# Latent causal attention followed by a top-one routed mixture of experts

A Trainium2 kernel in raw Bass, and a series of changes to it. Each change is traced through the code, then its result is given.

The kernel gives each engine its own instruction stream and orders the streams with semaphores. `attention` first normalises and projects x to a latent, then runs 16 (batch, head group) rounds of 12 steps: PE puts scores in three PSUM banks, ScalarE takes exponentials into four `PR` buffers, GpSimd masks the diagonal steps, and PE multiplies by the values. Side work (row maxima, the next batch's queries, keys and values) passes through a ring of four PSUM banks; PE counts filled banks in `ring_ready`, and VectorE counts finished events in `ring_done`. `experts` then takes 39 slots of 128 rows: GpSimd gathers rows through `IDX`, PE runs the two layers of the slot's expert, and GpSimd scatters the result to `out`.

## The inputs

The reference program's inputs, by name, type and shape:

~~~text
L0_attn_x: float32 [4, 1024, 256]
L0_attn_Wc_down: float32 [256, 128]
L0_attn_Wq_up: float32 [128, 256]
L0_attn_Wkv_up: float32 [128, 32]
L0_attn_Wc_proj: float32 [256, 256]
L0_ffn_centroids: float32 [8, 256]
L0_ffn_ln_g: float32 [8, 256]
L0_ffn_ln_b: float32 [8, 256]
L0_ffn_W1: float32 [8, 256, 1024]
L0_ffn_b1: float32 [8, 1024]
L0_ffn_W2: float32 [8, 1024, 256]
L0_ffn_b2: float32 [8, 256]
~~~

## The kernel

This version passes the check below. Parts that the changes do not touch are left out, as marked.

~~~python
from contextlib import ExitStack
import concourse.bass as bass
import concourse.mybir as mybir
F32 = mybir.dt.float32
BF16 = mybir.dt.bfloat16
I32 = mybir.dt.int32
U32 = mybir.dt.uint32
ALU = mybir.AluOpType
ACT = mybir.ActivationFunctionType
AX = mybir.AxisListType.X
ds = bass.ds
P = 128
B, T, D = 4, 1024, 256
NTOK = B * T
NT = NTOK // P
TB = T // P
NH, HD = 16, 16
LAT = D // 2
GH = 4
NG = NH // GH
NQ = 512
QC = T // NQ
DC = D // P
EPS = 1e-5
SCALE = 1.0 / HD ** 0.5
LOWEST = -3.0e38
E, F = 8, 1024
FC = F // P
NPAR = 2 * DC + FC
NS = NT + E - 1
QPART = (0, 0, 0, 1, 1, 2)
KPART = (0, 1, 2, 0, 1, 0)
NR = len(QPART) * HD
KR = NR + 3
NB = B * NG
LATE = E - 2
QT = 4
RX = 4
OBT = 8
STEPS = [(c, j, max(0, j - c * (NQ // P)) * P) for c in range(QC) for j in range((c + 1) * (NQ // P))]
DIAG = [s for s, (c, j, off) in enumerate(STEPS) if j >= c * (NQ // P)]
LAST = len(STEPS) - 1
C0 = NQ // P - 1
PER = [max(1, NQ // (NQ - off) // 2 * 2) if NQ - off <= NQ // 2 else 1 for _, _, off in STEPS]
UNITS = [[tuple(range(h, h + per)) for h in range(0, GH, per)] for per in PER]
UNIT_AT = [sum(len(u) for u in UNITS[:s]) for s in range(len(STEPS) + 1)]
NU = UNIT_AT[-1]
RB = 4
RING = 4
STB = 3
SUMS = {0: (10,), 1: (11,), 3: (0,), 4: (1, 2), 5: (3,), 7: (4,), 8: (5,), 9: (6,), 10: (7,), 11: (8, 9)}
# ... lines 52 to 54 left out
BW = NQ // P
MS = GH * BW
# ... lines 57 to 66 left out
SETS = [max_units(c) for c in range(QC)]
MAXES = SETS[0] + SETS[1]
NM = len(MAXES)
SET_FIRST = [0, len(SETS[0])]
SET_LAST = [len(SETS[0]) - 1, NM - 1]
M_STEPS = 4
FIRST = ("k", "q00", "q01", "q10", "q11")
PIECES = {"q00": (0, 2), "q01": (0, 6), "k": (1, 3), "q10": (2, 2), "q11": (2, 6)}
ORDER = list(PIECES)
VALUES_AT = (1, 8)
KEPT = 2 * QC * HD
KEYS_AT = (1, 9)
def piece_no(b, name):
    return (b - 1) * len(ORDER) + ORDER.index(name)
def rows_of(name):
    return 2 * QC * HD if name == "k" else P
LEAD = 38
EARLY = 20
MIDDLE = 45
MLAT = 5
FIRST_MLAT = (4, 5)
# ... lines 88 to 114 left out
EVENTS, EVENT_AT = schedule()
TURN_AT = 3
CAST_BY_SCALAR = [EVENTS.index(("piece", 1, name)) for name in ("q00", "q01")]
LATE_AT = 4
PARTS_AT = 7
DONE = []
# ... lines 121 to 125 left out
DONE_AT = [DONE.index(event) + 1 for event in range(len(EVENTS))]
def beyond(t, start):
    return not isinstance(t, int) or t > start
def inside(t, end):
    return not isinstance(t, int) or t < end
def past(eng, sem, n):
    if beyond(n, 0):
        eng.wait_ge(sem, n)
def alone(eng, spare):
    eng.sem_inc(spare, 1)
def build(nc, x, Wc_down, Wq_up, Wkv_up, Wc_proj, centroids, ln_g, ln_b, W1, b1, W2, b2, out):
    nc.disable_value_cache = True
    with ExitStack() as ctx:
        sb = lambda name, shape, dt=F32: ctx.enter_context(nc.sbuf_tensor(name, shape, dt))
        sem = lambda name: ctx.enter_context(nc.semaphore(name))
        x1_rows = nc.dram_tensor("x1_rows", (NTOK, D), F32, kind="Internal").ap()
# ... lines 142 to 145 left out
        IDX = sb("IDX", [P, NS], I32)
        EX = sb("EX", [P, NS], I32)
# ... lines 148 to 152 left out
        Y = sb("Y", [P, NT * D])
        LT = sb("LT", [P, NTOK])
        LX = sb("LX", [P, NT, E])
# ... lines 156 to 159 left out
        PT = sb("PT", [P, NPAR, E])
# ... lines 161 to 163 left out
        G = thirds[0:E, 0:NPAR * P]
# ... lines 165 to 180 left out
def rows_in(LT, k):
    return LT[:, k * QT * D:(k + 1) * QT * D].rearrange("p (i d) -> p i d", d=D)
def attention(nc, eps, eps2, spare, xv, Wc_down, Wq_up, Wkv_up, Wc_proj, centroids, ident, identb, Y, W1s, w1_v, w1_in,
              W2s, w2_v, w2_in, LT, LX, Wpx, xr_in, x1_rows, causal, thirds, lg, G, params, masks, IDX, EX, PT):
    below, ones, ints, intp = masks
    with ExitStack() as ctx:
        sb = lambda name, shape, dt=F32: ctx.enter_context(nc.sbuf_tensor(name, shape, dt))
        sem = lambda name: ctx.enter_context(nc.semaphore(name))
        psum = lambda name, shape, dt=F32: ctx.enter_context(nc.psum_tensor(name, shape, dt))
# ... lines 190 to 192 left out
        Q = W2s[:, 0:4, :].rearrange("p e f -> p (e f)").bitcast(BF16)\
            .rearrange("p (g c h q) -> p g c h q", g=NG, c=QC, h=GH)
        room_kv = sb("room_kv", [P, 4 * NQ])
        K = [room_kv[:, k * T // 2:(k + 1) * T // 2].bitcast(BF16) for k in range(2)]
        V = [room_kv[:, T + k * 2 * TB * HD:T + (k + 1) * 2 * TB * HD].rearrange("p (j d u) -> p j d u", j=TB, u=2)
# ... lines 198 to 202 left out
        MP = [sb(f"MP{k}", [P, QC + 1, MS]) for k in range(2)]
        mx = sb("mx", [P, MS])
        mr = sb("mr", [P, 2, MS])
        NMX = [sb(f"NMX{c}", [P, 3, MS], BF16) for c in range(QC)]
        MT = [sb(f"MT{c}", [3 * MS, P], BF16) for c in range(QC)]
# ... lines 208 to 215 left out
        q_in = [sem(f"q_in{g}") for g in range(NG)]
        def parts(name):
            if name == "k":
                return [t[:, :] for t in (K1, K2, K3)]
            c = int(name[-1])
            return [t[:, int(name[1]), c * NQ:(c + 1) * NQ] for t in (T1, T2, T3)]
        def weights(name):
            half = 2 * int(name[1])
            return WqT[:, half:half + 2, :, :].rearrange("p g d h -> p (g d h)")
        def piece(pe, b, name, bank):
            if name == "k":
                for c in range(QC):
                    last = pe.matmul(bank[2 * c * HD:2 * (c + 1) * HD, :], Wkv[:, :],
                                     LT[:, b * T + c * NQ:b * T + (c + 1) * NQ], start=True, stop=True)
                return last
            c = int(name[-1])
            return pe.matmul(bank, weights(name), LT[:, b * T + c * NQ:b * T + (c + 1) * NQ], start=True, stop=True)
        def send_keys(sp, b, part):
            for r in range(len(KPART)):
                for c in range(QC):
                    if KPART[r] == part:
                        sp.dma_start(K[b % 2][r * HD:(r + 1) * HD, c * NQ:(c + 1) * NQ],
                                     (K1, K2, K3)[part][2 * c * HD:(2 * c + 1) * HD, :]).then_inc(k_in, 16)
        def send_queries(sp, g, part, chunks=range(QC)):
            half, quarter = divmod(g, 2)
            rows = slice(quarter * GH * HD, (quarter + 1) * GH * HD)
            for r in range(len(QPART)):
                for c in chunks:
                    if QPART[r] == part:
                        sp.dma_start(Q[r * HD:(r + 1) * HD, g, c, :, :].rearrange("d h q -> d (h q)"),
                                     (T1, T2, T3)[part][rows, half, c * NQ:(c + 1) * NQ]).then_inc(q_in[g], 16)
        bank = psum("bank", [P, 8, NQ])
        W = QT * D
        X = Y
        XN = [W1s[:, 0, (2 + k) * F:(3 + k) * F].rearrange("p (i d) -> p i d", i=QT) for k in range(2)]
        XT = [W1s[:, c, e * F:(e + 1) * F].rearrange("p (c t) -> p c t", c=DC) for c, e in ((1, 2), (1, 3), (0, 5), (0, 1), (1, 1))]
        Wd = W1s[:, 0, 4 * F:4 * F + DC * LAT].rearrange("p (c n) -> p c n", c=DC)
        LC = W1s[:, 0, 4 * F + D:4 * F + D + NQ]
        Cn = W1s[0:E, 0, 4 * F + D + NQ:5 * F]
        SD = sb("SD", [P, NT])
        CT = sb("CT", [P, DC, 2 * HD])
# ... lines 257 to 293 left out
        HT = QT - 1
# ... lines 295 to 302 left out
        def norm_sync(sp):
            for t in range(N1):
                sp.dma_start(X[:, t * W:(t + 1) * W].rearrange("p (i d) -> p i d", d=D),
                             xv[:, t * QT:(t + 1) * QT, :]).then_inc(x_in[t], 16)
                if t == 1:
                    sp.dma_start(Wd[:, :, :], Wc_down.rearrange("(c p) n -> p c n", p=P)).then_inc(w_in, 16)
                    sp.dma_start(Wq[:, :], Wq_up[:, :]).then_inc(w_in, 16)
                    sp.dma_start(Wkv[:, :], Wkv_up[:, :]).then_inc(w_in, 16)
                    sp.dma_start(Cn, centroids[:, :]).then_inc(c_in, 16)
            def made(name, part):
                sp.wait_ge((first1, first2, first3)[part], FIRST.index(name) + 1)
            sp.wait_ge(ones_set, 6)
            for name, part in (("k", 0), ("q00", 0), ("k", 1), ("q00", 1), ("k", 2), ("q00", 2), ("q01", 0), ("q01", 1), ("q01", 2)):
                made(name, part)
                if name == "k":
                    send_keys(sp, 0, part)
                else:
                    send_queries(sp, 0, part, (int(name[2]),))
        def norm_gpsimd(pool):
            pool.memset(ident[:, :], 0.0).then_inc(masks_made, 1)
            pool.memset(identb[:, :], 0.0).then_inc(masks_made, 1)
            pool.memset(causal[:, :], 0.0).then_inc(masks_made, 1)
            pool.wait_ge(masks_made, 3)
            for m in (ident, identb):
                pool.affine_select(out=m[:, :], in_=m[:, :], compare_op=ALU.not_equal, fill=1.0, base=0,
                                   pattern=[[-1, P]], channel_multiplier=1).then_inc(masks_made, 1)
            m = causal[:, NQ - P:NQ]
# ... lines 330 to 336 left out
            def third(name):
                i, _, rest = spot(name)
                pool.wait_ge(first2, i + 1)
                pool.tensor_tensor(parts(name)[2], rest, parts(name)[1], ALU.subtract).then_inc(first3, 1)
            def part(t):
                pool.wait_ge(rstd, t + 1)
                past(pool, xt_ready, t - 1)
# ... lines 344 to 372 left out
        def norm_vector(dve):
# ... lines 374 to 397 left out
            def remainder(name):
                i, bank, rest = spot(name)
                dve.wait_ge(first1, i + 1)
                dve.tensor_tensor(rest, bank, parts(name)[0], ALU.subtract).then_inc(first_left, 1)
                if name == "k":
                    dve.tensor_copy(R1[KEPT:2 * KEPT, :], bank).then_inc(v_copied, 1)
            def norm(t):
                dve.wait_ge(rstd, t + 1)
# ... lines 406 to 440 left out
        def down(pe, t):
            pe.wait_ge(xt_copied, t + 1)
            past(pe, lt_copied, t)
            for c in range(DC):
                mm = pe.matmul(ltp[t], Wd[:, c, :], XT[t % 5][:, c, :], start=c == 0, stop=c == DC - 1)
            mm.then_inc(lt_ready, 1)
# ... lines 447 to 462 left out
        def norm_tensor(pe):
            pe.wait_ge(masks_made, 6)
            for _ in range(3):
                pe.matmul(room[0][:, :], ident[:, :], causal[:, :], start=True, stop=True)
            pe.wait_ge(w_in, 48)
            def turn(t):
                past(pe, xt_copied, t - 1)
                for i in range(QT):
                    if i < HT:
                        pe.wait_ge(xn_dve, HT * t + i + 1)
                    else:
                        pe.wait_ge(xn_pool, (QT - HT) * t + i - HT + 1)
                    for c in range(DC):
                        last = pe.transpose(xtp[t % 2][:, c, i * P:(i + 1) * P], XN[t % 2][:, i, c * P:(c + 1) * P],
                                            ident[:, :])
                last.then_inc(xt_ready, 1)
            def first(name):
                i, bank, _ = spot(name)
                pe.wait_ge(wq_turned, 1)
                pe.wait_ge(lt_copied, QC)
                past(pe, first_left, i - 1)
                if i == FIRST.index("k") + 2:
                    pe.wait_ge(v_copied, 1)
                piece(pe, 0, name, bank).then_inc(first_ready, 1)
            def c_turn():
                pe.wait_ge(c_step, 3)
                for c in range(DC):
                    last = pe.transpose(lxp[0][:, c * E:(c + 1) * E], Cn[:, c * P:(c + 1) * P], ident[0:E, 0:E])
                last.then_inc(c_turned, 1)
            turn(0)
            turn(1)
            down(pe, 0)
            down(pe, 1)
            turn(2)
            first("k")
            first("q00")
            c_turn()
            down(pe, 2)
            turn(3)
            first("q01")
            down(pe, 3)
            x_parts(pe, 0)
            turn(4)
            first("q10")
            x_fold(pe, 0)
            down(pe, 4)
            turn(5)
            first("q11")
            x_parts(pe, 1)
            down(pe, 5)
            turn(6)
            x_fold(pe, 1)
            return lambda: turn(7)
        def norm_scalar(act):
            act.wait_ge(eps_set, 1)
            act.activation(root_eps[:, :], eps[:, :], ACT.Sqrt)
            def root(t, k):
                act.wait_ge(aggr, t + 1)
                act.activation(SD[:, t * QT:(t + 1) * QT], mv[k][:, :, 1], ACT.Sqrt, bias=eps[:, :]).then_inc(sd_ready, 1)
            def x_copy(b):
                act.wait_ge(lx_ready, b + 1)
                act.activation(LC, lxp[b], ACT.Copy).then_inc(lx_copied, 1)
            def latent(t, k):
                act.wait_ge(lt_ready, t + 1)
                act.activation(LT[:, t * (QT * P):(t + 1) * (QT * P)], ltp[t], ACT.Copy).then_inc(lt_copied, 1)
            def second(name):
                i, _, rest = spot(name)
                act.wait_ge(first_left, i + 1)
                act.activation(parts(name)[1], rest, ACT.Copy).then_inc(first2, 1)
            def turned(t):
                act.wait_ge(xt_ready, t + 1)
                act.activation(XT[t % 5][:, :, :], xtp[t % 2][:, :, :], ACT.Copy).then_inc(xt_copied, 1)
            def c_copy():
                act.wait_ge(folds, 1)
                act.wait_ge(c_turned, 1)
                act.activation(CT[:, :, 0:E], lxp[0][:, 0:DC * E].rearrange("p (c e) -> p c e", c=DC),
                               ACT.Copy).then_inc(c_copied, 1)
            def first(name):
                i, bank, _ = spot(name)
                act.wait_ge(first_ready, i + 1)
                act.activation(parts(name)[0], bank, ACT.Copy).then_inc(first1, 1)
            root(0, 0)
            root(1, 1)
# ... lines 546 to 581 left out
        PR = [W2s[:, 4 + k, :].rearrange("p (h q) -> p h q", h=GH) for k in range(RB - 1)]
        late = [W1s[:, c, LATE * F:E * F].rearrange("p (h q) -> p h q", h=GH) for c in range(DC)]
        PR.append(late[0])
        OS, DEN = [late[1][:, c, :] for c in range(QC)], [late[1][:, QC + c, :] for c in range(QC)]
        RC = [sb(f"RC{c}", [P, 2 * GH * NQ // P]) for c in range(QC)]
        den_rows = nc.dram_tensor("den_rows", (QC, 2 * GH, NQ), F32, kind="Internal").ap()
        YT = Y[:, :].rearrange("p (c t) -> p c t", c=DC)
        ST = [bank[:, k, :] for k in range(STB)]
        OB = bank[:, STB, :]
        ring = [bank[:, k, :] for k in (6, 7, 5, 4)]
        ring_ready = sem("ring_ready")
        ring_done = sem("ring_done")
        part1 = sem("part1")
        part2 = sem("part2")
        part3 = sem("part3")
        m_in = [[sem(f"m_in{g}_{c}") for c in range(QC)] for g in range(NG)]
        merged = sem("merged")
        m_step = sem("m_step")
        nmx_ready = sem("nmx_ready")
        st_ready = sem("st_ready")
        exp_done = sem("exp_done")
        masked = sem("masked")
# ... lines 604 to 613 left out
        NQD = NT // QT
        rows = [rows_in(LT, k) for k in range(RX)]
        YC = Y[:, :].rearrange("p (c t) -> p c t", c=DC)
# ... lines 617 to 630 left out
        ROOT = 5
        SOON = 4
        CHOSEN = (4 * QT, 6 * QT, NT)
# ... lines 634 to 636 left out
        TE = NT + 1
# ... lines 638 to 655 left out
        OH = carve(E * TE // 2).bitcast(BF16).rearrange("p (e t) -> p e t", e=E)
# ... lines 657 to 672 left out
        NQT = NT // OBT
        counts_q = Y[:, 0:OBT * P // 2].bitcast(BF16).rearrange("p (q t) -> p q t", t=OBT)
        counts_a = Y[:, NQ:NQ + OBT * NS // 2].bitcast(BF16).rearrange("p (a t) -> p a t", t=OBT)
        TQ = Y[:, 2 * NQ:2 * NQ + NT * P // 2].bitcast(BF16).rearrange("p (q t) -> p q t", t=NT)
        TA = Y[:, 6 * NQ:6 * NQ + NT * 3 * NS // 2].bitcast(BF16).rearrange("p (k a t) -> p k a t", k=3, t=NT)
# ... lines 678 to 715 left out
        MADE = 15
        def route_masks(pool):
            pool.memset(below[:, :], 1.0).then_inc(made, 1)
            pool.memset(ones[:, :], 1.0).then_inc(made, 1)
            pool.iota(ints[:, :], pattern=[[1, P]], base=0, channel_multiplier=0).then_inc(made, 1)
            pool.iota(intp[:, :], pattern=[[0, 1]], base=0, channel_multiplier=1).then_inc(made, 1)
            pool.wait_ge(made, 4)
            pool.affine_select(out=below[:, :], in_=below[:, :], compare_op=ALU.is_gt, fill=0.0, base=0,
                               pattern=[[1, P]], channel_multiplier=-1).then_inc(made, 1)
            pool.wait_ge(pj_ready, 2 * QT)
            pool.tensor_copy(counts_q, over(ints[:, :], [P, P, OBT], 2)).then_inc(made, 1)
            pool.memset(keep, 1.0).then_inc(made, 1)
            pool.memset(OH, 0.0).then_inc(made, 1)
            pool.tensor_copy(iota, ints[:, 0:2 * NT]).then_inc(made, 1)
            pool.tensor_scalar(first_slot, ints[:, 0:NT], float(P), None, ALU.mult).then_inc(made, 1)
            pool.tensor_scalar(prio, ints[:, 0:E], -1.0, float(E), ALU.mult, ALU.add).then_inc(made, 1)
            pool.tensor_scalar(part, intp[:, :], -1.0, float(P), ALU.mult, ALU.add).then_inc(made, 1)
            pool.tensor_scalar(backward, ints[:, 0:NT], -1.0, float(NT - 1), ALU.mult, ALU.add).then_inc(made, 1)
            pool.wait_ge(made, 13)
            pool.memset(keep[:, :, 0:1], 0.0).then_inc(made, 1)
            pool.tensor_scalar(counts_a, counts_q[:, 0:NS, :], float(P), None, ALU.mult).then_inc(made, 1)
        def route_tensor(pe, begin, end):
            pe.wait_ge(wp_step, 6)
# ... lines 739 to 808 left out
        def sort_tensor(pe):
# ... lines 810 to 813 left out
            last.then_inc(par_t, 1)
            pe.wait_ge(made, MADE)
            pe.wait_ge(oh_ready, len(CHOSEN))
            pe.matmul(tot, ones[:, :], OH, start=True, stop=True).then_inc(counts, 1)
            pe.matmul(pfx, below[:, :], OH[:, :, 1:TE], start=True, stop=True).then_inc(counts, 1)
            for t in range(NT):
                if t % OBT == 0:
# ... lines 821 to 827 left out
        def choose(dve, k):
            first, end = (0,) + CHOSEN[:k], CHOSEN[k]
            ts, width, n = slice(first[-1], end), end - first[-1], 4 * k
            dve.wait_ge(made, MADE)
            dve.wait_ge(lg_step, 2 * end // QT)
            dve.tensor_reduce(best[:, ts], lg[:, ts, :], AX, ALU.max).then_inc(rt, 1)
# ... lines 834 to 842 left out
        def sort_vector(dve):
# ... lines 844 to 867 left out
            for h in range(NQT):
# ... lines 869 to 873 left out
                dve.wait_ge(eq_ready, h + 1)
                dve.tensor_scalar(TA[:, 1, :, ts], TA[:, 0, :, ts], part, None, ALU.mult).then_inc(tables_ready, 1)
                dve.tensor_tensor(TA[:, 2, :, ts], TA[:, 0, :, ts], over(backward[:, ts], [P, NS, OBT], 1),
                                  ALU.mult).then_inc(tables_ready, 1)
# ... lines 878 to 886 left out
        def parts_sent(eng, b, name):
            if name == "k":
                eng.wait_ge(k_in, 16 * QC * len(QPART) * b)
            else:
                for g in (2 * int(name[1]), 2 * int(name[1]) + 1):
                    eng.wait_ge(q_in[g], 16 * QC * len(QPART) * b)
        @block.tensor
        def _(pe):
# ... lines 895 to 914 left out
            def event(k):
                kind, a, b = EVENTS[k]
                if k >= RING:
                    pe.wait_ge(ring_done, DONE_AT[k - RING])
                bank = ring[k % RING]
                if kind == "max":
# ... lines 921 to 941 left out
            def pv(n, s):
                c, j, off = STEPS[s]
                pe.wait_ge(exp_done, NU * n + UNIT_AT[s + 1])
                if s in DIAG:
                    pe.wait_ge(masked, len(DIAG) * n + DIAG.index(s) + 1)
                if j == 0:
                    pe.wait_ge(o_copied, QC * n + c)
                if s == 0 and n == 0:
                    pe.wait_ge(lx_done, B)
                if s == 0 and n % NG == 0:
                    pe.wait_ge(ring_done, DONE_AT[EVENTS.index(("values", n // NG, None))])
                for h in range(GH):
                    last = pe.matmul(OB[32 * h:32 * h + 32, off:NQ],
                                     V[n // NG % 2][:, j, :, :].rearrange("p d u -> p (d u)"),
                                     PR[(len(STEPS) * n + s) % RB][:, h, off:NQ], start=j == 0, stop=s in (C0, LAST))
                last.then_inc(pv_done, 1)
            last_turn = norm_tensor(pe)
            for k in range(EVENT_AT[0]):
                if k == 0:
                    pe.wait_ge(first_left, len(FIRST))
                if k == 1:
                    last_turn()
                if k == 2:
                    pe.wait_ge(lx_done, B - 2)
                if k == 3:
                    pe.wait_ge(lt_copied, N1 - 2)
                if k == LATE_AT:
                    down(pe, N1 - 2)
                if k == PARTS_AT:
                    pe.wait_ge(xt_copied, N1)
                    x_parts(pe, B - 2)
# ... lines 973 to 977 left out
            for n in range(NB):
                for s in range(len(STEPS)):
# ... lines 980 to 995 left out
                    if n == NB - 1 and s == TURN_AT:
                        pe.wait_ge(ring_done, len(DONE))
                        pe.wait_ge(wp_step, 4)
                        for c in range(DC):
# ... lines 1000 to 1010 left out
                    if n == NB - 1 and s > TURN_AT + 2 and s - TURN_AT - 3 < QT:
                        route_tensor(pe, s - TURN_AT - 3, s - TURN_AT - 2)
            for t in (LAST - 1, LAST):
                pv(NB - 1, t)
            route_tensor(pe, QT, NT)
            sort_tensor(pe)
        @block.scalar
        def _(act):
            def second(b, name):
                act.wait_ge(ring_done, DONE_AT[EVENTS.index(("piece", b, name))])
                parts_sent(act, b, name)
                act.activation(parts(name)[1], R1[0:rows_of(name), :], ACT.Copy).then_inc(part2, 1)
            def first_part(k):
                _, b, name = EVENTS[k]
                act.wait_ge(ring_ready, k + 1)
                parts_sent(act, b, name)
                act.activation(parts(name)[0], ring[k % RING][0:rows_of(name), :], ACT.Copy).then_inc(part1, 1)
            def out_copy(n, c):
                act.wait_ge(pv_done, len(STEPS) * n + (LAST if c else C0) + 1)
                past(act, o_out[c], 32 * n)
                act.activation(OS[c], OB[:, :], ACT.Copy).then_inc(o_copied, 1)
            latent, x_copy = norm_scalar(act)
            for n in range(NB):
                b, g = divmod(n, NG)
                for s, (c, j, off) in enumerate(STEPS):
                    t = len(STEPS) * n + s
                    if s == 2 and 0 < n < NB - 1:
                        out_copy(n - 1, 1)
                    for u in range(UNIT_AT[s], UNIT_AT[s + 1]):
                        heads = UNITS[s][u - UNIT_AT[s]]
                        act.wait_ge(st_ready, NU * n + u + 1)
                        if u == UNIT_AT[s] and t >= RB:
                            act.wait_ge(pv_done, t - RB + 1)
                        act.activation(PR[t % RB][:, heads[0]:heads[-1] + 1, off:NQ], unit_of(ST[(NU * n + u) % STB], s),
                                               ACT.Exp, scale=SCALE).then_inc(exp_done, 1)
                        for k in range(EVENT_AT[NU * n + u], EVENT_AT[NU * n + u + 1]):
                            if k in CAST_BY_SCALAR:
                                first_part(k)
                    if n == 0 and s == 0:
                        latent(N1 - 1, 1)
                    if n == 0 and s == 1:
                        x_copy(B - 1)
                    if s == C0 + 3 and n < NB - 1:
                        out_copy(n, 0)
                    for name in PIECES:
                        if (g, s - 1) == PIECES[name] and b < B - 1:
                            second(b + 1, name)
            out_copy(NB - 1, 1)
            route_scalar(act)
            sort_scalar(act)
        @block.vector
        def _(dve):
            def first_part(k, b, name):
                parts_sent(dve, b, name)
                dve.tensor_copy(parts(name)[0], ring[k % RING][0:rows_of(name), :]).then_inc(part1, 1)
            def residual(k):
                _, b, name = EVENTS[k]
                dve.wait_ge(part1, piece_no(b, name) + 1)
                dve.wait_ge(part3, piece_no(b, name))
                rows = rows_of(name)
                if name == "k":
                    dve.tensor_copy(R1[KEPT:KEPT + rows, :], ring[k % RING][0:rows, :]).then_inc(v_copied, 1)
                dve.tensor_tensor(R1[0:rows, :], ring[k % RING][0:rows, :], parts(name)[0], ALU.subtract)\
                   .then_inc(ring_done, 1)
            def values(k, b):
                v = ring[k % RING][:, 0:BW * KEPT].rearrange("p (i c u d) -> p c i u d", i=BW, c=QC, u=2)[:, :, :, 1, :]
                to = V[b % 2][:, :, :, 0].rearrange("p (c i) d -> p c i d", c=QC)
                past(dve, pv_done, len(STEPS) * NG * (b - 1))
                dve.tensor_copy(to, v).then_inc(ring_done, 1)
            def max_rows(k, r, c):
                b, g = divmod(r, NG)
                if r:
                    dve.wait_ge(m_in[(r - 1) % NG][c], 16 * ((r - 1) // NG + 1))
                dve.tensor_copy(MT[c][:, :], ring[k % RING][0:3 * MS, 0:P // 2].bitcast(BF16)).then_inc(ring_done, 1)
            def take_max(k, r, n):
                done = DONE_AT[k]
                chunks = MAXES[n]
                if n in SET_FIRST and r >= 2:
                    dve.wait_ge(nmx_ready, QC * (r - 2) + SET_FIRST.index(n) + 1)
                if any(chunk[-1] for chunk in chunks):
                    past(dve, ring_done, done - 2)
                at = 0
                for h, i, key, w, diag in chunks:
# ... lines 1094 to 1101 left out
                    at += w
                op.then_inc(ring_done, 1)
            def merge(k, r):
                dve.wait_ge(ring_done, DONE_AT[k])
                past(dve, nmx_ready, QC * r)
                dve.tensor_tensor(mx[:, :], MP[r % 2][:, 1, :], MP[r % 2][:, 2, :], ALU.max).then_inc(merged, 1)
# ... lines 1108 to 1110 left out
            def out_copy(n, c):
                dve.wait_ge(pv_done, len(STEPS) * n + (LAST if c else C0) + 1)
                dve.wait_ge(o_out[c], 32 * n)
                dve.tensor_copy(OS[c], OB[:, :]).then_inc(o_copied, 1)
# ... lines 1115 to 1147 left out
            for n in range(NB):
                for s in range(len(STEPS)):
# ... lines 1150 to 1159 left out
                    if n == NB - 1 and s == TURN_AT + 1:
                        dve.wait_ge(wp_turned, 1)
                        dve.tensor_copy(R1[:, :], ring[0]).then_inc(wp_step, 1)
                    if n == NB - 1 and s == TURN_AT + 3:
                        dve.wait_ge(wp_turned, 2)
# ... lines 1165 to 1171 left out
                        inverse(n, 0)
                    if s == 7 and n and n % 2 == 0:
                        inverse(n - 1, 1)
            route_vector(dve, 0, 1)
            inverse(NB - 1, 1)
            route_vector(dve, 1, NQD)
            sort_vector(dve)
        @block.gpsimd
        def _(pool):
            def third(b, name, left):
                pool.wait_ge(part2, piece_no(b, name) + 1)
                parts_sent(pool, b, name)
                _, p2, p3 = parts(name)
                pool.tensor_tensor(p3, left, p2, ALU.subtract).then_inc(part3, 1)
            def split_max(r, c):
                k = EVENTS.index(("max", r, SET_LAST[c]))
                pool.wait_ge(ring_done, DONE_AT[k])
                if r:
                    pool.wait_ge(ring_ready, EVENTS.index(("m", r - 1, c)) + 1)
                if c:
                    pool.wait_ge(merged, r + 1)
# ... lines 1193 to 1211 left out
            def splits(lo, hi):
                for k in range(lo, hi):
                    kind, r, n = EVENTS[k]
                    if kind == "max" and n in SET_LAST:
                        split_max(r, SET_LAST.index(n))
            norm_gpsimd(pool)
            splits(0, EVENT_AT[0])
            for n in range(NB):
                b, g = divmod(n, NG)
                for s in range(len(STEPS)):
                    t = len(STEPS) * n + s
                    if s in DIAG:
                        off = STEPS[s][2]
                        pool.wait_ge(exp_done, NU * n + UNIT_AT[s + 1])
                        alone(pool, spare)
                        p = PR[t % RB][:, :, off:off + P]
                        pool.affine_select(out=p, in_=p, compare_op=ALU.is_ge, fill=0.0, base=0,
                                           pattern=[[0, GH], [1, P]], channel_multiplier=-1).then_inc(masked, 1)
                    splits(EVENT_AT[NU * n + UNIT_AT[s]], EVENT_AT[NU * n + UNIT_AT[s + 1]])
                    for name in PIECES:
                        if (g, s - 2) == PIECES[name] and b < B - 1:
                            third(b + 1, name, R1[0:rows_of(name), :])
                    if s == 1 and n and n % 2 == 0:
                        normalise(n - 1, 0)
                    if s == LAST and n and n % 2 == 0:
                        normalise(n - 1, 1)
            normalise(NB - 1, 0)
            route_masks(pool)
            normalise(NB - 1, 1)
        @block.sync
        def _(sp):
            def keys(b):
                for part, made in enumerate((part1, part2, part3)):
                    sp.wait_ge(made, piece_no(b, "k") + 1)
                    send_keys(sp, b, part)
            def queries(b, g):
                for part, made in enumerate((part1, part2, part3)):
                    if b:
                        sp.wait_ge(made, piece_no(b, f"q{g // 2}1") + 1)
                    send_queries(sp, g, part)
            def send_max(r, c):
                b, g = divmod(r, NG)
                sp.wait_ge(ring_done, DONE_AT[EVENTS.index(("m", r, c))])
                sp.dma_start(Q[NR:NR + 3, g, c, :, :].rearrange("a h q -> a (h q)"), MT[c][:, :]).then_inc(m_in[g][c], 16)
            def send_out(n, c):
# ... lines 1257 to 1279 left out
            for n in range(NB):
                b, g = divmod(n, NG)
                for s in range(len(STEPS)):
                    if n == 0 and s in (5, 9):
                        queries(0, 2 if s == 5 else 3)
                    if s == 4 and n == 1:
                        sp.wait_ge(lt_copied, N1)
                        sp.wait_ge(first3, len(FIRST))
                        sp.wait_ge(lx_done, B)
                    if s == 4 and n == NB - 3:
                        sp.dma_start(Wpx[:, :, 0:D], Wc_proj.rearrange("(c p) n -> p c n", p=P)).then_inc(wp_in, 16)
                        for last in (("piece", B - 1, "q11"), ("values", B - 1, None)):
                            sp.wait_ge(ring_ready, EVENTS.index(last) + 1)
                        for g in range(NG):
                            sp.wait_ge(q_in[g], 16 * QC * len(QPART) * B)
# ... lines 1295 to 1329 left out
            for part in params:
                sp.dma_start(G[:, at:at + part.shape[1]], part[:, :]).then_inc(par_in, 16)
                at += part.shape[1]
            route_sync(sp, store_den, spread_den)
def experts(nc, spare, b2, ident, eps, eps2, Y, W1s, w1_in, W2s, w2_in, x1_rows, LT, IDX, EX, PT, first_x, out):
    with ExitStack() as ctx:
        sb = lambda name, shape, dt=F32: ctx.enter_context(nc.sbuf_tensor(name, shape, dt))
        sem = lambda name: ctx.enter_context(nc.semaphore(name))
        psum = lambda name, shape, dt=F32: ctx.enter_context(nc.psum_tensor(name, shape, dt))
        RING = 8
        FH = F // NQ
        b2s = sb("b2s", [P, E * D])
        XG = sb("XG", [P, D])
        X1, XF = Y[:, 0:RING * D], Y[:, RING * D:2 * RING * D]
        XN = sb("XNf", [P, D])
        XNT = sb("XNT", [P, 2 * DC * P])
        WS = LT[:, 0:DC * F].rearrange("p (c f) -> p c f", c=DC)
        HT = [LT[:, DC * F + k * F:DC * F + (k + 1) * F].rearrange("p (f t) -> p f t", f=FC) for k in range(2)]
        z1 = sb("z1", [P, D])
        on = sb("on", [P, D])
        O = sb("O", [P, D])
# ... lines 1351 to 1374 left out
        ws_ready = sem("ws_ready")
        relued = sem("relued")
        y_ready = sem("y_ready")
        biased = sem("biased")
        z1_ready = sem("z1_ready")
        o_ready = sem("o_ready")
        io_set = sem("io_set")
        scattered = sem("scattered")
        AHEAD = 3
        block = ctx.enter_context(nc.Block())
        def expert(eng, t):
            return eng.value_load(EX[0:1, ds(t, 1)], min_val=0, max_val=E - 1)
        def norms_of(t):
            have = [k for k, u in enumerate((t - 1, t + AHEAD)) if 0 <= u < NS]
            return have[0], have[-1] + 1
        def steps(eng, step, first, end):
            for t in range(first):
                step(t, t % 2)
            with eng.Fori(0, (end - first) // 2) as t2:
                for i in range(first, first + 2):
                    step(2 * t2 + i, i % 2)
            for t in range(first + (end - first) // 2 * 2, NS):
                step(t, t % 2)
        def ring(buf, t):
            return buf[:, ds((t % RING) * D, D)]
        @block.sync
        def _(sp):
            sp.wait_ge(first_x[1], 16)
            sp.dma_start(b2s[:, :], b2.rearrange("(u e) d -> u (e d)", u=1).broadcast_to([P, E * D])).then_inc(b2_in, 16)
        @block.gpsimd
        def _(pool):
            def gather(t):
                pool.wait_ge(x1_kept, t)
                alone(pool, spare)
                pool.tensor_copy(ig[:, :], IDX[:, ds(t, 1)]).then_inc(ig_set, 1)
                pool.wait_ge(ig_set, t - RING + 1)
                alone(pool, spare)
                pool.indirect_dma_start(out=XG[:, :], out_offset=None, in_=x1_rows[:, :],
                                        in_offset=bass.IndirectOffsetOnAxis(ap=ig[:, :], axis=0),
                                        bounds_check=NTOK - 1, oob_is_err=False).then_inc(gathered, 16)
            def keep(t):
                pool.wait_ge(gathered, 16 * (t - RING + 1))
                alone(pool, spare)
                pool.tensor_copy(ring(X1, t), XG[:, :]).then_inc(x1_kept, 1)
            def scatter(t):
                past(pool, scattered, 16 * t)
                alone(pool, spare)
                pool.tensor_copy(io[:, :], IDX[:, ds(t, 1)]).then_inc(io_set, 1)
                pool.wait_ge(io_set, t + 1)
                pool.wait_ge(o_ready, t + 1)
                alone(pool, spare)
                pool.indirect_dma_start(out=out.rearrange("b t d -> (b t) d"),
                                        out_offset=bass.IndirectOffsetOnAxis(ap=io[:, :], axis=0),
                                        in_=O[:, :], in_offset=None,
                                        bounds_check=NTOK - 1, oob_is_err=False).then_inc(scattered, 16)
            for t in range(RING):
                gather_first(pool, Y, x1_rows, IDX, first_x, t)
            pool.memset(XG[:, :], 0.0).then_inc(zeroed, 1)
            pool.wait_ge(zeroed, 1)
            for t in range(RING):
                pool.wait_ge(first_x[t], 16)
                pool.sem_inc(x1_kept, 1)
            gather(RING)
            scatter(0)
            with pool.Fori(1, NS - RING) as t:
                keep(t + RING - 1)
                gather(t + RING)
                scatter(t)
            keep(NS - 1)
            with pool.Fori(NS - RING, NS) as t:
                scatter(t)
            pool.wait_ge(scattered, 16 * NS)
        @block.tensor
        def _(pe):
            def turn_x(t):
                pe.wait_ge(xn_ready, t + 1)
                past(pe, xnt_ready, DC * t)
                for c in range(DC):
                    last = pe.transpose(xp[:, c * P:(c + 1) * P], XN[:, c * P:(c + 1) * P], ident[:, :])
                last.then_inc(xt_ready, 1)
            def up(t, k, halves=range(FH)):
                pe.wait_ge(xnt_ready, DC * (t + 1))
                for i in halves:
                    pe.wait_ge(ws_ready, FH * t + i + 1)
                    for f in range(FC // FH):
                        at = (i * (FC // FH) + f) * P
                        for c in range(DC):
                            mm = pe.matmul(hp[k][i][:, f, :], WS[:, c, at:at + P], XNT[:, (k * DC + c) * P:(k * DC + c + 1) * P],
                                           start=c == 0, stop=c == DC - 1)
                    mm.then_inc(h_ready, 1)
            def down(t, k, e):
                past(pe, z1_ready, t)
                pe.wait_ge(relued, FC * (t + 1))
                for f in range(FC):
                    mm = pe.matmul(yp[:, :], HT[k][:, f, :], W2s[:, ds(e, 1), f * D:(f + 1) * D],
                                   start=f == 0, stop=f == FC - 1)
                mm.then_inc(y_ready, 1)
            def step(t, k):
                e = expert(pe, t)
                if inside(t + 1, NS):
                    up(t + 1, 1 - k)
                if inside(t + 2, NS):
                    turn_x(t + 2)
                down(t, k, e)
            turn_x(0)
            up(0, 0, (0,))
            turn_x(1)
            up(0, 0, (1,))
            pe.wait_ge(w2_in, 16 * E)
            steps(pe, step, 1, NS - 2)
        @block.scalar
        def _(act):
            def roots(t, lo, hi):
                act.wait_ge(aggr, t + AHEAD + 1)
                last = act.activation(sd[:, lo:hi], mv[:, lo:hi, 1], ACT.Sqrt, bias=eps[:, :])
                if hi == 2:
                    last = act.activation(sd[:, 2:3], mv[:, 1, 1:2], ACT.Sqrt, bias=eps2[:, :], scale=1.0 + EPS)
                last.then_inc(rooted, 1)
            def copy_w(t):
                e = expert(act, t)
                for i in range(FH):
                    past(act, h_ready, FH * (t - 1) + i + 1 if beyond(t, 0) else 0)
                    act.activation(WS[:, :, i * NQ:(i + 1) * NQ], W1s[:, :, ds(e * F + i * NQ, NQ)], ACT.Copy)\
                       .then_inc(ws_ready, 1)
            def relu(t, k):
                e = expert(act, t)
                past(act, y_ready, t - 1)
                for i in range(FH):
                    act.wait_ge(h_ready, FH * t + i + 1)
                    for f in range(FC // FH):
                        ff = i * (FC // FH) + f
                        act.activation(HT[k][:, ff, :], hp[k][i][:, f, :], ACT.Relu,
                                       bias=PT[:, 2 * DC + ff, ds(e, 1)]).then_inc(relued, 1)
            def step(t, k):
                roots(t, *(norms_of(t) if isinstance(t, int) else (0, 2)))
                if inside(t + 2, NS):
                    copy_w(t + 2)
                if inside(t + 1, NS):
                    relu(t + 1, 1 - k)
            act.wait_ge(w1_in, 16 * E)
            copy_w(0)
            for t in range(-AHEAD, 0):
                roots(t, *norms_of(t))
            copy_w(1)
            relu(0, 0)
            steps(act, step, 1, NS - AHEAD)
            roots(NS, *norms_of(NS))
        @block.vector
        def _(dve):
            def affine(t, e):
                dve.wait_ge(xt_ready, t + 1)
                past(dve, h_ready, FH * (t - 1))
                for c in range(DC):
                    dve.tensor_scalar(XNT[:, ds((t % 2) * (DC * P) + c * P, P)], xp[:, c * P:(c + 1) * P], PT[:, c, ds(e, 1)],
                                      PT[:, DC + c, ds(e, 1)], ALU.mult, ALU.add).then_inc(xnt_ready, 1)
            def step(t, lo, hi, turn=True):
                k = t + AHEAD
                a, c = t + AHEAD, t - 1
# ... lines 1533 to 1591 left out
_INS = ['L0_attn_x', 'L0_attn_Wc_down', 'L0_attn_Wq_up', 'L0_attn_Wkv_up', 'L0_attn_Wc_proj', 'L0_ffn_centroids',
        'L0_ffn_ln_g', 'L0_ffn_ln_b', 'L0_ffn_W1', 'L0_ffn_b1', 'L0_ffn_W2', 'L0_ffn_b2']
_OUTS = [((4, 1024, 256), 'float32')]
def kernel(**inputs):
# ... lines 1596 to 1601 left out
    for name in _INS:
        a = _np.ascontiguousarray(inputs[name])
        arrays[f"in_{name}_dram"] = a
        args.append(nc.dram_tensor(f"in_{name}_dram", a.shape, _mybir.dt.from_np(a.dtype), kind="ExternalInput").ap())
    for i, (shape, dtype) in enumerate(_OUTS):
        dt = _mybir.dt.from_np(_np.dtype(dtype))
        args.append(nc.dram_tensor(f"out_{i}_dram", shape, dt, kind="ExternalOutput").ap())
# ... lines 1609 to 1613 left out
~~~

## The check

Each version is built for the chip and then run in the instruction-level simulator with its race detector on. The run must end, and the outputs must be finite and agree with the reference within bounds. A version can fail by a data race (a PSUM bank conflict among them), a semaphore race, a deadlock, NaN or inf, wrong values, a read of memory that it has not written, or a refusal by the build. The simulator fills memory that was never written with NaN and refuses most reads of bytes that still belong to an earlier tile.

## Change 1, to the kernel above

~~~diff
--- before.py
+++ after.py
@@ -236,11 +236,11 @@
                     if KPART[r] == part:
                         sp.dma_start(K[b % 2][r * HD:(r + 1) * HD, c * NQ:(c + 1) * NQ],
                                      (K1, K2, K3)[part][2 * c * HD:(2 * c + 1) * HD, :]).then_inc(k_in, 16)
-        def send_queries(sp, g, part, chunks=range(QC)):
+        def send_queries(sp, g, part):
             half, quarter = divmod(g, 2)
             rows = slice(quarter * GH * HD, (quarter + 1) * GH * HD)
             for r in range(len(QPART)):
-                for c in chunks:
+                for c in range(QC):
                     if QPART[r] == part:
                         sp.dma_start(Q[r * HD:(r + 1) * HD, g, c, :, :].rearrange("d h q -> d (h q)"),
                                      (T1, T2, T3)[part][rows, half, c * NQ:(c + 1) * NQ]).then_inc(q_in[g], 16)
@@ -312,12 +312,11 @@
             def made(name, part):
                 sp.wait_ge((first1, first2, first3)[part], FIRST.index(name) + 1)
             sp.wait_ge(ones_set, 6)
-            for name, part in (("k", 0), ("q00", 0), ("k", 1), ("q00", 1), ("k", 2), ("q00", 2), ("q01", 0), ("q01", 1), ("q01", 2)):
-                made(name, part)
-                if name == "k":
-                    send_keys(sp, 0, part)
-                else:
-                    send_queries(sp, 0, part, (int(name[2]),))
+            for part in range(3):
+                made("k", part)
+                send_keys(sp, 0, part)
+                made("q01", part)
+                send_queries(sp, 0, part)
         def norm_gpsimd(pool):
             pool.memset(ident[:, :], 0.0).then_inc(masks_made, 1)
             pool.memset(identb[:, :], 0.0).then_inc(masks_made, 1)
@@ -512,7 +511,7 @@
             down(pe, 5)
             turn(6)
             x_fold(pe, 1)
-            return lambda: turn(7)
+            turn(7)
         def norm_scalar(act):
             act.wait_ge(eps_set, 1)
             act.activation(root_eps[:, :], eps[:, :], ACT.Sqrt)
@@ -591,6 +590,8 @@
         ring = [bank[:, k, :] for k in (6, 7, 5, 4)]
         ring_ready = sem("ring_ready")
         ring_done = sem("ring_done")
+        kept = sem("kept")
+        rest_ready = sem("rest_ready")
         part1 = sem("part1")
         part2 = sem("part2")
         part3 = sem("part3")
@@ -955,12 +956,8 @@
                                      V[n // NG % 2][:, j, :, :].rearrange("p d u -> p (d u)"),
                                      PR[(len(STEPS) * n + s) % RB][:, h, off:NQ], start=j == 0, stop=s in (C0, LAST))
                 last.then_inc(pv_done, 1)
-            last_turn = norm_tensor(pe)
+            norm_tensor(pe)
             for k in range(EVENT_AT[0]):
-                if k == 0:
-                    pe.wait_ge(first_left, len(FIRST))
-                if k == 1:
-                    last_turn()
                 if k == 2:
                     pe.wait_ge(lx_done, B - 2)
                 if k == 3:
@@ -1017,7 +1014,11 @@
         @block.scalar
         def _(act):
             def second(b, name):
-                act.wait_ge(ring_done, DONE_AT[EVENTS.index(("piece", b, name))])
+                k = EVENTS.index(("piece", b, name))
+                if k in CAST_BY_SCALAR:
+                    act.wait_ge(rest_ready, CAST_BY_SCALAR.index(k) + 1)
+                else:
+                    act.wait_ge(ring_done, DONE_AT[k])
                 parts_sent(act, b, name)
                 act.activation(parts(name)[1], R1[0:rows_of(name), :], ACT.Copy).then_inc(part2, 1)
             def first_part(k):
@@ -1025,6 +1026,8 @@
                 act.wait_ge(ring_ready, k + 1)
                 parts_sent(act, b, name)
                 act.activation(parts(name)[0], ring[k % RING][0:rows_of(name), :], ACT.Copy).then_inc(part1, 1)
+                act.wait_ge(part3, piece_no(b, name))
+                act.activation(R1[0:rows_of(name), :], ring[k % RING][0:rows_of(name), :], ACT.Copy).then_inc(kept, 1)
             def out_copy(n, c):
                 act.wait_ge(pv_done, len(STEPS) * n + (LAST if c else C0) + 1)
                 past(act, o_out[c], 32 * n)
@@ -1065,6 +1068,10 @@
                 dve.tensor_copy(parts(name)[0], ring[k % RING][0:rows_of(name), :]).then_inc(part1, 1)
             def residual(k):
                 _, b, name = EVENTS[k]
+                if k in CAST_BY_SCALAR:
+                    dve.wait_ge(kept, CAST_BY_SCALAR.index(k) + 1)
+                    dve.sem_inc(ring_done, 1)
+                    return
                 dve.wait_ge(part1, piece_no(b, name) + 1)
                 dve.wait_ge(part3, piece_no(b, name))
                 rows = rows_of(name)
@@ -1178,6 +1185,10 @@
             sort_vector(dve)
         @block.gpsimd
         def _(pool):
+            def rest(b, name):
+                pool.wait_ge(kept, CAST_BY_SCALAR.index(EVENTS.index(("piece", b, name))) + 1)
+                left = R1[0:rows_of(name), :]
+                pool.tensor_tensor(left, left, parts(name)[0], ALU.subtract).then_inc(rest_ready, 1)
             def third(b, name, left):
                 pool.wait_ge(part2, piece_no(b, name) + 1)
                 parts_sent(pool, b, name)
@@ -1228,6 +1239,9 @@
                         pool.affine_select(out=p, in_=p, compare_op=ALU.is_ge, fill=0.0, base=0,
                                            pattern=[[0, GH], [1, P]], channel_multiplier=-1).then_inc(masked, 1)
                     splits(EVENT_AT[NU * n + UNIT_AT[s]], EVENT_AT[NU * n + UNIT_AT[s + 1]])
+                    for name in ("q00", "q01"):
+                        if n == 0 and (g, s) == PIECES[name]:
+                            rest(1, name)
                     for name in PIECES:
                         if (g, s - 2) == PIECES[name] and b < B - 1:
                             third(b + 1, name, R1[0:rows_of(name), :])
~~~

The change sends batch 0's queries for both chunks together, runs turn(7) inside norm_tensor without the first_left wait, and moves the remainders of two pieces from VectorE to ScalarE and GpSimd. Two things are to be checked: whether first ring events write banks only after remainder has read them, and whether ring_done, raised by dve.sem_inc, counts only finished VectorE work at each value waited for.

`pe.wait_ge(first_left, len(FIRST))` is gone, and events 0 to 3 wait for no `ring_done`, since `if k >= RING:` is false for them. In front of event 0 now stands `turn(7)`, with its waits for `xn_dve` up to 24 and `xt_copied` at 6. The break does not lie here.

The raises in `values`, `max_rows` and the old path of `residual` ride on VectorE instructions that read a bank, and the one in `take_max` rides on a VectorE instruction too. The new branch has only `dve.wait_ge(kept, CAST_BY_SCALAR.index(k) + 1)` before `dve.sem_inc(ring_done, 1)`. `kept` covers ScalarE's reads; through `ring_ready` the printed waits take it back on VectorE only to `DONE_AT[k - RING]`. The Trainium skill's "PSUM — Partial Sum Buffer" states that the sequencer waits for earlier instructions to be dispatched, not completed.

Let d be `DONE_AT[k]`, with VectorE's reads d-2 and d-1 in flight and the count at d-3. The `sem_inc` lifts it to d-2. A later event's `pe.wait_ge(ring_done, DONE_AT[k - RING])`, asking for d-2, passes, and PE writes the bank that VectorE is reading.

Verdict: it fails with a semaphore race.

Result: the version failed with a semaphore race.

~~~text
SemaphoreRace: DVE (I-6526) increments semaphore 159:ring_done from 41 to 42 and is not ordered after PE (I-383)'s wait for it >= 40, which can be met by DVE (I-12792) (incremented it to 40) and also by this update: on hardware the wait may pass after either.
~~~

## Change 2, to the kernel above

This one passes the check and is taken as given; a later change starts from it.

~~~diff
--- before.py
+++ after.py
@@ -236,11 +236,11 @@
                     if KPART[r] == part:
                         sp.dma_start(K[b % 2][r * HD:(r + 1) * HD, c * NQ:(c + 1) * NQ],
                                      (K1, K2, K3)[part][2 * c * HD:(2 * c + 1) * HD, :]).then_inc(k_in, 16)
-        def send_queries(sp, g, part, chunks=range(QC)):
+        def send_queries(sp, g, part):
             half, quarter = divmod(g, 2)
             rows = slice(quarter * GH * HD, (quarter + 1) * GH * HD)
             for r in range(len(QPART)):
-                for c in chunks:
+                for c in range(QC):
                     if QPART[r] == part:
                         sp.dma_start(Q[r * HD:(r + 1) * HD, g, c, :, :].rearrange("d h q -> d (h q)"),
                                      (T1, T2, T3)[part][rows, half, c * NQ:(c + 1) * NQ]).then_inc(q_in[g], 16)
@@ -312,12 +312,11 @@
             def made(name, part):
                 sp.wait_ge((first1, first2, first3)[part], FIRST.index(name) + 1)
             sp.wait_ge(ones_set, 6)
-            for name, part in (("k", 0), ("q00", 0), ("k", 1), ("q00", 1), ("k", 2), ("q00", 2), ("q01", 0), ("q01", 1), ("q01", 2)):
-                made(name, part)
-                if name == "k":
-                    send_keys(sp, 0, part)
-                else:
-                    send_queries(sp, 0, part, (int(name[2]),))
+            for part in range(3):
+                made("k", part)
+                send_keys(sp, 0, part)
+                made("q01", part)
+                send_queries(sp, 0, part)
         def norm_gpsimd(pool):
             pool.memset(ident[:, :], 0.0).then_inc(masks_made, 1)
             pool.memset(identb[:, :], 0.0).then_inc(masks_made, 1)
@@ -512,7 +511,7 @@
             down(pe, 5)
             turn(6)
             x_fold(pe, 1)
-            return lambda: turn(7)
+            turn(7)
         def norm_scalar(act):
             act.wait_ge(eps_set, 1)
             act.activation(root_eps[:, :], eps[:, :], ACT.Sqrt)
@@ -955,12 +954,8 @@
                                      V[n // NG % 2][:, j, :, :].rearrange("p d u -> p (d u)"),
                                      PR[(len(STEPS) * n + s) % RB][:, h, off:NQ], start=j == 0, stop=s in (C0, LAST))
                 last.then_inc(pv_done, 1)
-            last_turn = norm_tensor(pe)
+            norm_tensor(pe)
             for k in range(EVENT_AT[0]):
-                if k == 0:
-                    pe.wait_ge(first_left, len(FIRST))
-                if k == 1:
-                    last_turn()
                 if k == 2:
                     pe.wait_ge(lx_done, B - 2)
                 if k == 3:
~~~

## Change 3, on top of change 2

~~~diff
--- before.py
+++ after.py
@@ -1376,7 +1376,7 @@
         io_set = sem("io_set")
         scattered = sem("scattered")
         AHEAD = 3
-        block = ctx.enter_context(nc.Block())
+        block = ctx.enter_context(nc.Block(no_gpsimd_drain=True))
         def expert(eng, t):
             return eng.value_load(EX[0:1, ds(t, 1)], min_val=0, max_val=E - 1)
         def norms_of(t):
~~~

The change passes no_gpsimd_drain=True to the nc.Block of experts, so the block ends without draining GpSimd. Two things are to be checked: whether the final wait on scattered covers every scatter's writes to out before the kernel ends, and whether every other GpSimd instruction and gather into XG or X1 has finished, by some semaphore wait, before the block's end.

`NS` is 32 + 8 - 1 = 39. GpSimd issues `scatter(0)`, t = 1 to 30 in `pool.Fori(1, NS - RING)`, and t = 31 to 38 in the last loop: 39 scatters, each adding 16. `past(pool, scattered, 16 * t)` holds scatter t until all earlier ones have given their full count, so no count mixes two of them. The last line, `pool.wait_ge(scattered, 16 * NS)`, asks for 624 = 39 * 16, which is reached only when scatter 38 too has landed in `out`.

The `memset` of `XG` is closed by `pool.wait_ge(zeroed, 1)`, and each of the eight `first_x` semaphores is waited for at 16. The 31 gathers of t = 8 to 38 are closed by `keep`, whose last call waits for `gathered` at 496.

`keep(NS - 1)` copies into `X1` ahead of the last eight `io` copies. The Trainium skill's "GPSIMD Engine Reference" states that a core starts an instruction after its share of the one before, and that completion needs all eight cores. Scatter 38's wait for `io_set` at 39 therefore covers that copy, and a drain has nothing left to wait for.

Verdict: it passes the check.

Result: the version passed the check.

## Change 4, to the kernel above

~~~diff
--- before.py
+++ after.py
@@ -1381,7 +1381,7 @@
         io_set = sem("io_set")
         scattered = sem("scattered")
         AHEAD = 3
-        block = ctx.enter_context(nc.Block())
+        block = ctx.enter_context(nc.Block(no_gpsimd_drain=True))
         def expert(eng, t):
             return eng.value_load(EX[0:1, ds(t, 1)], min_val=0, max_val=E - 1)
         def norms_of(t):
~~~

The change builds the nc.Block of experts with no_gpsimd_drain=True, which leaves out the GpSimd drain at the block's end. Two things are to be checked: whether all GpSimd work on XG, X1, ig and io is known complete through semaphores when the block closes, and whether pool.wait_ge(scattered, 16 * NS) is reached only after all rows of out have landed.

The `memset` of `XG` is awaited at `zeroed`, and each of the eight `first_x` semaphores at 16. `gather(RING)` and the 30 trips of `pool.Fori(1, NS - RING)` make 31 gathers, t = 8 to 38. Each copies into `ig` and waits, `pool.wait_ge(ig_set, t - RING + 1)`, up to 31. Each transfer into `XG` is awaited by the `keep` of the same t, up to 16 * 31 = 496 for `keep(NS - 1)`. That call's copy into `X1` raises `x1_kept` to 39, which no GpSimd line awaits. Eight `io` copies over all 128 partitions follow it, and scatter 38 waits for `io_set` at 39. The Trainium skill's "GPSIMD Engine Reference" states that each core takes its next instruction after its share of the last, and that completion joins eight cores. The count of 39 thus closes `X1` and `io` together.

The scatters number 1 + 30 + 8 = 39. `past(pool, scattered, 16 * t)` lets scatter t go only after t full counts of 16, so no two are in flight together. `pool.wait_ge(scattered, 16 * NS)` needs 624, the sum of all 39, and each transfer's full 16 means that its data has landed. No GpSimd instruction follows this wait, so the block closes over finished work.

Verdict: it passes the check.

Result: the version passed the check.
